# A change to a kernel

A Trainium2 kernel in raw Bass. Each change is traced through the code before it is run; then its result is given, and at the end why.

## The inputs

From the reference program:

~~~python
kernel_name = 'mk_gnn_resnorm_d2_gnn_r32_1b0e1d'
~~~

The reference program's inputs, by name, type and shape:

~~~text
x: float32 [3125, 128]
src: int32 [53125]
dst: int32 [53125]
edge_type_3: int32 [53125]
edge_weight: float32 [53125]
L0_gnn_W_self1: float32 [128, 150]
L0_gnn_W_neigh1: float32 [128, 150]
L0_gnn_b1: float32 [150]
L0_gnn_W_self2: float32 [150, 128]
L0_gnn_W_neigh2: float32 [150, 128]
L0_gnn_b2: float32 [128]
L1_gnn_W: float32 [3, 128, 128]
L1_gnn_gamma: float32 [128]
L1_gnn_beta: float32 [128]
L1_gnn_running_mean: float32 [128]
L1_gnn_running_var: float32 [128]
~~~

## The kernel

This version passes the check below. Parts that the changes do not touch are left out, as marked.

~~~python
from contextlib import ExitStack
import concourse.bass as bass
from concourse import mybir
F32 = mybir.dt.float32
F16 = mybir.dt.float16
BF16 = mybir.dt.bfloat16
I32 = mybir.dt.int32
ALU = mybir.AluOpType
ACT = mybir.ActivationFunctionType
AX = mybir.AxisListType
P = 125
SLOTS = 5
BANK = 512
ROUND = 12582912.0
# ... lines 15 to 20 stand in the diff
def gnn_block(nc, x, edges, ew, w_self1, w_neigh1, b1, w_self2, w_neigh2, b2,
              w_rel, gamma, beta, run_mean, run_var, out):
    E = edges.shape[1]
    src, dst, etype = (edges[k, 0:E] for k in range(3))
    N, F = x.shape
# ... lines 26 to 31 stand in the diff
    DTRIPS = TILES // SLOTS
    ACC = TILES * F
    BANKS = -(-ACC // BANK)
    WINDOW = P * J
    COLS = TILES * J
# ... lines 37 to 43 stand in the diff
    assert H * WEIGHT_LIMIT * (2 * F * X_LIMIT * WEIGHT_LIMIT + BIAS_LIMIT) < 65504
    assert KEYS * J <= BANK and HALF <= BANK and KEYS % 2 == 0
    with ExitStack() as ctx:
        def sb(name, shape, dt=F32):
            return ctx.enter_context(nc.sbuf_tensor(name, shape, dt))
        def sem(name):
            return ctx.enter_context(nc.semaphore(name))
        def sems(name, n=SLOTS):
            return [sem(f"{name}{k}") for k in range(n)]
        def region(name, size):
            size = -(-size // 4) * 4
            whole = sb(name, [128, size // 4])
            def cutter(start=0):
                at = [start]
                def cut(shape, dt=F32):
                    n = 1
                    for d in shape[1:]:
                        n *= d
                    words = -(-n * mybir.dt.size(dt) // 4)
                    assert at[0] + words <= size // 4, (name, shape)
                    ap = whole[0:shape[0], at[0]:at[0] + words]
                    at[0] += words
                    if dt != F32:
                        ap = ap.bitcast(dt)
                    ap = ap[:, 0:n]
                    if len(shape) == 3:
                        ap = ap.rearrange("p (a b) -> p a b", b=shape[2])
                    if len(shape) == 4:
                        ap = ap.rearrange("p (a b c) -> p a b c", b=shape[2], c=shape[3])
                    return ap
                return cut
            return cutter
# ... lines 76 to 81 stand in the diff
        DEG = BANKS * BANK
        x_sb = sb("x_sb", [P, TILES, F])
        w1s = sb("w1s", [F, H])
# ... lines 85 to 91 left out
        eps = sb("eps", [128, 1])
# ... lines 93 to 98 left out
        stats = sb("stats", [P, SLOTS, 6])
        mv = sb("mv", [P, SLOTS, 2])
        rstd = sb("rstd", [P, SLOTS])
# ... lines 102 to 108 stand in the diff
        cut = big()
        dst_all = cut([P, CHUNKS], I32)
        before_lim = cut([P, TILES])
        below = cut([P, CHUNKS])
        win = cut([P, LISTS, COLS], I32)
# ... lines 114 to 123 stand in the diff
        ones_f = cut([P, 1])
        outside_h = cut([128, 16], F16)
# ... lines 126 to 132 stand in the diff
        cut = pairs()
        src_hot = [cut([RANKS, P * w], BF16) for w in SPLIT]
# ... lines 135 to 165 stand in the diff
        g_src_i, g_dst_i, g_typ_i, g_rel_i = (cut([P, CHUNKS], I32) for _ in range(4))
        g_dst_f, g_dst_hi, g_dst_lo, g_src_f, g_typ_f, g_is_r1, g_w_sb, g_scale = (cut([P, CHUNKS]) for _ in range(8))
# ... lines 168 to 172 left out
        cut = slots()
# ... lines 174 to 176 left out
        cut = features()
        g_g_sb = cut([P, TILES, F])
        cut = pairs()
# ... lines 180 to 188 left out
        cut = big(2 * TILES * F + 12 * CHUNKS + N + P + SLOTS * (1 + F))
# ... lines 190 to 196 left out
        ident_made = sem("ident_made")
# ... lines 198 to 205 left out
        rows_saved = sem("rows_saved")
# ... lines 207 to 209 left out
        fields_ready = sem("fields_ready")
        rank_hot_ready = sem("rank_hot_ready")
        sorted_out = sem("sorted_out")
        sorted_kept = sem("sorted_kept")
# ... lines 214 to 228 left out
        g_ready = sem("g_ready")
# ... lines 230 to 236 stand in the diff
        var2_ready = sem("var2_ready")
        root2_ready = sem("root2_ready")
        x1_ready = sem("x1_ready")
        x1_kept = sem("x1_kept")
        turned2 = sem("turned2")
        cols2_ready = sem("cols2_ready")
        y_ready = sem("y_ready")
        y_kept = sem("y_kept")
        y_stored = sems("y_stored")
        place_made = sem("place_made")
        idx_ready = sem("idx_ready")
        landed = sems("landed")
# ... lines 249 to 255 stand in the diff
        out_ready = sem("out_ready")
# ... lines 257 to 262 stand in the diff
        any_idx_ready = idx_ready
        any_landed = landed
        any_onehot_ready = dst_ready
# ... lines 266 to 296 left out
        def bank(k, a=0, b=BANK):
            return ps[:, k * BANK + a:k * BANK + b]
        def nth(trip, k):
# ... lines 300 to 305 stand in the diff
                start = eng.value_load(start_i[0:1, one(t)], min_val=0, max_val=E - WINDOW)
                eng.dma_start(win[:, :, bass.ds(t * J, J)],
                              edges[:, bass.ds(start, WINDOW)].rearrange("a (p j) -> p a j", j=J)).then_inc(WIN_IN[queue], 16)
        @block.sync
        def _(sp):
# ... lines 311 to 321 left out
            sp.dma_start(b2r[:], b2.rearrange("(a f) -> a f", a=1).partition_broadcast(P)).then_inc(W_IN, 16)
            sp.wait_ge(flag_ready, 1)
            fits = sp.value_load(flag_i[0:1, 0:1], min_val=0, max_val=1)
            with sp.If(fits):
                sp.wait_ge(numbers_ready, 1)
# ... lines 327 to 332 stand in the diff
                with sp.Fori(0, DTRIPS) as i:
# ... lines 334 to 338 left out
                for k in range(SLOTS):
                    sp.wait_ge(sums2_ready, nth(DTRIPS, k))
# ... lines 341 to 355 stand in the diff
                sp.dma_start(g_typ_i[:], etype.rearrange("(p c) -> p c", p=P)).then_inc(TYPES_IN, 16)
                sp.dma_start(g_w_sb[:], ew.rearrange("(p c) -> p c", p=P)).then_inc(TYPES_IN, 16)
                sp.dma_start(g_wr[:], w_rel.rearrange("r o i -> o r i")).then_inc(WR_IN, 16)
                for k, v in enumerate((gamma, beta, run_mean, run_var)):
                    sp.dma_start(g_bn[:, k, :], v.rearrange("(a f) -> a f", a=1).partition_broadcast(P)).then_inc(any_BN_IN, 16)
# ... lines 361 to 374 left out
        def _(pool):
# ... lines 376 to 405 left out
            with pool.If(fits):
                for k in range(SLOTS):
                    pool.wait_ge(sums2_ready, nth(DTRIPS, k))
# ... lines 409 to 423 stand in the diff
                nc.gpsimd.memset(g_zeros[:], 0.0).then_inc(any_const_made, 1)
                for layer, table in enumerate((x, g_table, y_table)):
                    if layer == 1:
                        for k in range(SLOTS):
                            pool.wait_ge(any_g_stored[k], 16 * DTRIPS)
# ... lines 429 to 431 left out
                    with pool.Fori(layer * TRIPS, (layer + 1) * TRIPS) as i:
                        for k in range(SLOTS):
# ... lines 434 to 436 left out
                            pool.indirect_dma_start(
                                out=g_feat[:, k, :], out_offset=None, in_=table,
                                in_offset=bass.IndirectOffsetOnAxis(ap=g_idx[:, k:k + 1], axis=0)).then_inc(any_landed[k], 16)
        @block.scalar
        def _(act):
# ... lines 442 to 447 left out
            with act.If(fits):
                copy = lambda o, a: nc.scalar.activation(o, a, ACT.Copy)
                for k in range(SLOTS):
                    act.sem_inc(sorted_kept, 1)
                    act.sem_inc(y_kept, 1)
                act.sem_inc(blocks_kept, GROUPS)
                act.sem_inc(self_kept, 1)
                with act.Fori(0, DTRIPS) as i:
# ... lines 456 to 462 stand in the diff
                        n = min(4, TILES - 4 * g)
                        act.wait_ge(blocks_ready, t * GROUPS + g + 1)
                        copy(adj[:, one(t), 4 * g * P:(4 * g + n) * P],
                             ps[0:P, g * BANK:g * BANK + n * P].rearrange("p (a f) -> p a f", a=1)).then_inc(blocks_kept, 1)
# ... lines 467 to 472 stand in the diff
                        copy(row_x[0:P, k, :], x_sb[:, one(i * SLOTS + k), :].rearrange("p a f -> p (a f)")).then_inc(row_ready, 1)
                    for k in range(SLOTS):
                        act.wait_ge(turned, nth(i + 1, k))
                        copy(cols[:, k, :].rearrange("p (a n) -> p a n", a=2)[:, :, 0:P],
                             bank(k, 0, 256).rearrange("p (a n) -> p a n", a=2)[:, :, 0:P]).then_inc(cols_ready, 1)
                    for k in range(SLOTS):
                        act.wait_ge(h_ready, nth(i + 1, k))
                        nc.scalar.activation(row_m[:, k, 0:P], bank(k, 256, 256 + P), ACT.Relu, bias=b1a[:])
                        nc.scalar.activation(row_x[0:H2, k, 0:P], ps[0:H2, k * BANK + 384:k * BANK + 384 + P], ACT.Relu,
                                             bias=b1b[:]).then_inc(relu_done, 1)
# ... lines 483 to 488 left out
                def second(i, slots_new):
# ... lines 490 to 497 left out
                    for k in range(SLOTS):
                        act.wait_ge(y_ready, nth(i + 2, k))
                        if not slots_new:
                            act.wait_ge(y_stored[k], 16 * i)
                        copy(y_slot[:, k, :], ps[0:P, k * BANK:k * BANK + R * F]).then_inc(y_kept, 1)
# ... lines 503 to 523 stand in the diff
                        for k in range(SLOTS):
                            act.wait_ge(any_chunk_done, nth(i + 1 + TRIPS * layer, k))
                            nc.scalar.copy(g_idx[:, k:k + 1], rows[:, bass.ds(i * SLOTS + k, 1)]).then_inc(any_idx_ready, 1)
                for k in range(SLOTS):
                    act.sem_inc(any_y_kept, 1)
# ... lines 529 to 569 left out
        def _(dve):
            V = nc.vector
            steps = [0]
            def step(instruction):
                steps[0] += 1
                instruction.then_inc(dve_step, 1)
                dve.wait_ge(dve_step, steps[0])
# ... lines 577 to 616 left out
            step(V.memset(outside, 0.0))
# ... lines 618 to 628 stand in the diff
            step(V.tensor_copy(flag_row, ps[0:1, 0:2 * BANK].rearrange("p (b c) -> p b c", b=2)[:, :, 0:HALF]))
# ... lines 630 to 639 left out
            fits = dve.value_load(flag_i[0:1, 0:1], min_val=0, max_val=1)
# ... lines 641 to 647 stand in the diff
                step(V.scalar_tensor_tensor(out=dst_lo, in0=dst_lo, scalar=1.0, in1=is_in, op0=ALU.add, op1=ALU.mult))
                step(V.tensor_scalar(src_n, win_w.rearrange("p t j -> p (t j)"), 1.0, 0.5, ALU.add, ALU.mult))
                V.tensor_tensor(src_n, src_n, is_r1, ALU.mult).then_inc(dve_step, 1)
# ... lines 651 to 664 stand in the diff
                    step(V.tensor_copy(ahead[:, h * HALF:(h + 1) * HALF, 0:1],
                                       ps[0:P, (2 + h) * BANK:(2 + h) * BANK + HALF].rearrange("p (c a) -> p c a", a=1)))
                for j in range(1, J):
                    step(V.tensor_tensor(ahead[:, :, j], ahead[:, :, j - 1], marks[:, :, j - 1], ALU.add))
# ... lines 669 to 686 stand in the diff
                        dve.wait_ge((first_used, self_ready)[h], t + 1)
                        for f, hot in ((0, src_hot[h]), (1, dst_hot[h])):
                            made = V.tensor_tensor(
# ... lines 690 to 732 left out
                with dve.Fori(0, DTRIPS) as i:
                    for k in range(SLOTS):
# ... lines 735 to 750 left out
                        V.bn_aggr(mv[:, k, :], stats[:, k, :]).then_inc(var2_ready, 1)
                    for k in range(SLOTS):
                        dve.wait_ge(root2_ready, nth(i + 1, k))
                        V.reciprocal(rstd[:, k:k + 1], rstd[:, k:k + 1]).then_inc(root_inv, 1)
                        dve.wait_ge(root_inv, i * SLOTS + k + 1)
# ... lines 756 to 805 stand in the diff
                def step(instruction):
                    steps[0] += 1
                    instruction.then_inc(any_dve_step, 1)
                    dve.wait_ge(any_dve_step, steps[0])
# ... lines 810 to 910 left out
        def _(pe):
# ... lines 912 to 922 left out
            for h in range(2):
                for j in range(J):
                    last = mm(ps[0:P, (2 + h) * BANK:(2 + h) * BANK + HALF], lower, marks[:, h * HALF:(h + 1) * HALF, j],
                              start=(j == 0), stop=(j == J - 1))
            last.then_inc(buckets_counted, 1)
            pe.wait_ge(limits_checked, 1)
            mm(ps[0:1, 7 * BANK:7 * BANK + 16], ones_all, outside_h, start=True, stop=True).then_inc(limits_summed, 1)
            pe.wait_ge(flag_ready, 1)
# ... lines 931 to 937 stand in the diff
                pe.wait_ge(ranks_parts, 1)
# ... lines 939 to 954 stand in the diff
                    pe.wait_ge(sorted_kept, nth(DTRIPS + 1, k))
                with pe.Fori(0, TILES) as t:
                    for h, w in enumerate(SPLIT):
# ... lines 958 to 960 left out
                        for b in range(w):
# ... lines 962 to 970 left out
                            last = mm(ps[0:P, g * BANK + n * P:g * BANK + (n + 1) * P], s_hot[:, :, b], d_hot[:, :, b],
# ... lines 972 to 1012 left out
                with pe.Fori(0, DTRIPS) as i:
                    for k in range(SLOTS):
                        pe.wait_ge(y_kept, nth(i + 1, k))
                        for b in range(TILES):
                            last = mm(ps[0:P, k * BANK:k * BANK + 2 * F],
# ... lines 1018 to 1020 left out
                    for k in range(SLOTS):
                        pe.wait_ge(x1_ready, nth(i + 1, k))
                        nc.tensor.transpose(bank(k, 384, 384 + P), row_x[0:P, k, :], ident[0:P, 0:P]).then_inc(turned2, 1)
                    for k in range(SLOTS):
                        pe.wait_ge(cols2_ready, nth(i + 1, k))
# ... lines 1026 to 1040 stand in the diff
                    mm(acc[0:P, b * BANK:b * BANK + width], g_zeros[:], g_node_iota[:, 0:width], start=True, stop=False,
# ... lines 1042 to 1129 left out
~~~

## The check

Each version is built for the chip and then run in the instruction-level simulator with its race detector on. The run must end, and the outputs must be finite and agree with the reference within bounds. A version can fail by a data race, a semaphore race, a deadlock, NaN or inf, wrong values, a read of memory that it has not written, or a refusal by the build. The simulator fills memory that was never written with NaN and refuses most reads of bytes that still belong to an earlier tile. The race detector takes semaphore waits and drains, with what follows from them, as order. Queue order serves between TensorE's matmuls and transposes, except in the row-tile case below; on another engine it does not order a compute instruction's write after an earlier compute instruction's read, whatever the distance. It also counts as data races, when nothing orders them, two engines on one PSUM bank and 32-partition quadrant, reads included; two matmuls from different row tiles of one tiling mode into one bank and quadrant; and two Pool instructions in which different Q7 cores both read or both write the same 16 partitions, the cores being counted from each operand's start partition. A wait on an engine's compute instruction covers its earlier compute instructions. Most reads of SBUF or PSUM bytes last written under another tensor's name are refused, padding included.

## Change 1, to the kernel above

~~~diff
--- before.py
+++ after.py
@@ -15,6 +15,10 @@
 J = 19
 JP = 20
 EARLY = 14
+TYPE_STEP = 128
+WEIGHT_SCALE = 64.0
+BUILD_BANKS = 3
+LAG = 2
 RANKS = 128
 X_LIMIT, WEIGHT_LIMIT, BIAS_LIMIT, EDGE_LIMIT = 32.0, 0.2, 16.0, 500.0
 LOW = 2048.0
@@ -26,6 +30,7 @@
     H = w_self1.shape[1]
     R = w_rel.shape[0]
     LISTS = edges.shape[0]
+    GATHERED, HIGH, LOWER, FULL, DENSE = (k * BANK for k in (3, 4, 5, 6, 7))
     TILES, CHUNKS = N // P, E // P
     H2 = H - F
     TRIPS = CHUNKS // SLOTS
@@ -37,7 +42,11 @@
     KEYS = TILES + 1
     BUCKETS = KEYS * TILES
     HALF = BUCKETS // 2
+    RING = KEYS // 2
+    PAIRS = TILES // 2
     XW = 2 * F + 2
+    FIELDS = 4
+    SLOT_WORDS = (P * KEYS + TILES * FIELDS * KEYS) // 2
     SPLIT = (14, KEYS - 14)
     GROUPS = -(-TILES // 4)
     assert N == TILES * P and E == CHUNKS * P and TRIPS * SLOTS == CHUNKS and DTRIPS * SLOTS == TILES
@@ -76,6 +85,7 @@
         g_table = nc.dram_tensor("g_table", (N, F), F32).ap()
         y_table = nc.dram_tensor("y_table", (R * N, F), F32).ap()
         rows_dram = nc.dram_tensor("rows_dram", (P, COLS), I32).ap()
+        slots_dram = nc.dram_tensor("slots_dram", (RANKS, SLOT_WORDS), F32).ap()
         scales_dram = nc.dram_tensor("scales_dram", (P, 2 * COLS), F32).ap()
         ps = ctx.enter_context(nc.psum_tensor("ps", [128, 8 * BANK], F32))
         acc = ps
@@ -102,7 +112,7 @@
         big = region("big", TILES * N * 2)
         features = region("features", TILES * XW * 2)
         pairs = region("pairs", 13056)
-        slots = region("slots", 10240)
+        slots = region("slots", 11704)
         adj = big()([P, TILES, TILES * P], BF16)
         xhl = features()([P, TILES, XW], F16)
         ghl = pairs()([P, TILES, 2 * F], F16)
@@ -114,10 +124,11 @@
         win_w = cut([P, TILES, J])
         bucket = cut([P, KEYS, COLS], F16)
         before = cut([P, KEYS, COLS], F16)
-        record = cut([P, 2, KEYS * COLS], F16)
         rank_iota = cut([P, RANKS, JP], F16)
         rank_hot = cut([P, SLOTS, RANKS * JP], F16)
         rank = cut([P, TILES, JP], F16)
+        values = cut([P, FIELDS, COLS], F16)
+        record = cut([P, SLOTS, FIELDS * KEYS * JP], F16)
         lower = cut([P, P], F16)
         ident_h = cut([P, P], F16)
         ones_h = cut([P, P], F16)
@@ -126,7 +137,6 @@
         ones_all = cut([128, 1], F16)
         flag_row = cut([1, 2, HALF])
         outside = cut([128, 16])
-        cut = big(2 * CHUNKS + TILES + 5 * COLS + (4 * KEYS * COLS + RANKS * JP) // 2)
         src_n, dst_n, src_hi, src_lo, dst_hi, dst_lo, tile_of, is_in, is_self, typ_n, is_r1 = (
             cut([P, COLS]) for _ in range(11))
         rel_row = cut([P, COLS], I32)
@@ -135,31 +145,47 @@
         dst_hot = [cut([RANKS, P * w], BF16) for w in SPLIT]
         cut = slots()
         place_iota = [cut([RANKS, P, w], F16) for w in SPLIT]
-        buckets = cut([RANKS, TILES, 2 * KEYS], F16)
+        buckets = cut([RANKS, TILES, FIELDS * KEYS], F16)
+        type_part = pairs()([RANKS, TILES, KEYS], F16)
+        slots_saved_part = slots()([RANKS, SLOT_WORDS])
         x_low = pairs()([P, TILES * F])
         is_out = pairs()([128, TILES * F])
         cut = slots()
         row_x = cut([128, SLOTS, F])
         row_m = cut([128, SLOTS, F])
         cols = cut([F, SLOTS, 2 * 128])
-        low = sb("low", [P, 2, F])
+        low = cut([P, 2, F])
         ones_r = sb("ones_r", [RANKS, 1], BF16)
         cut = features()
         y_slot = cut([P, SLOTS, R * F])
         wr = cut([F, R * F])
         wrT = cut([F, R * F])
         cut = big()
+        x1hl = ghl
         rows_in = cut([P, COLS], I32)
         scales_in = cut([P, 2 * COLS])
-        idx_t = cut([P, SLOTS, J], I32)
-        feat_t = cut([P, SLOTS, J * F])
-        dst_t = cut([P, SLOTS, J * P])
+        idx_t = cut([P, 2, J], I32)
+        feat_t = cut([P, 2, J * F])
+        dst_t = cut([P, 2, J * P])
         place_f = cut([P, P])
-        z_t = cut([P, SLOTS, F])
         bn = cut([P, 4, F])
         bn_s = cut([P, F])
         bn_a = cut([P, F])
         bn_b = cut([P, F])
+        z_t = cut([P, 2, F])
+        result = cut([P, TILES, F])
+        x1_low = result.rearrange("p t f -> p (t f)")
+        slots_in = cut([RANKS, SLOT_WORDS])
+        places = [slots_in[:, a * P // 2:(a + w) * P // 2].bitcast(F16).rearrange("p (n b) -> p n b", b=w)
+                  for a, w in ((0, SPLIT[0]), (SPLIT[0], SPLIT[1]))]
+        records = slots_in[:, KEYS * P // 2:SLOT_WORDS].bitcast(F16).rearrange("p (t g) -> p t g", g=FIELDS * KEYS)
+        place_typ = [None, cut([RANKS, TILES, KEYS], F16), cut([RANKS, TILES, KEYS], F16)]
+        hots = [cut([RANKS, 5, P * w], F16) for w in SPLIT]
+        x1_self = cut([P, 2, F])
+        a02 = cut([P, RING, 2 * P], F16)
+        a1 = cut([P, RING, P])
+        sum_high = cut([F, 2 * P])
+        dense_sums = cut([F, 3, P])
         cut = big()
         g_mean_sb = cut([P, TILES, F])
         g_self_sb = cut([P, TILES, F])
@@ -230,7 +256,7 @@
         g_high = sem("g_high")
         bank_free = sem("bank_free")
         g_pairs = sem("g_pairs")
-        WR_IN, L1_IN = sem("WR_IN"), sem("L1_IN")
+        WR_IN, L1_IN, BN_IN = sem("WR_IN"), sem("L1_IN"), sem("BN_IN")
         wr_turned = sem("wr_turned")
         wr_kept = sem("wr_kept")
         sums2_ready = sem("sums2_ready")
@@ -249,7 +275,19 @@
         issued = sem("issued")
         dst_ready = sem("dst_ready")
         tile_done = sem("tile_done")
+        x1_high = sem("x1_high")
+        x1_pairs = sem("x1_pairs")
+        hots_made = sems("hots_made", 2)
+        block_built = sem("block_built")
+        block_kept = sem("block_kept")
+        block_used = sem("block_used")
+        self_copied = sem("self_copied")
+        sums_copied = sem("sums_copied")
+        sums_joined = sem("sums_joined")
+        dense_done = sem("dense_done")
         acc_read = sem("acc_read")
+        dense_read = sem("dense_read")
+        slots_saved = sem("slots_saved")
         bn_root = sem("bn_root")
         var3_ready = sem("var3_ready")
         root3_ready = sem("root3_ready")
@@ -257,6 +295,8 @@
         out_stored = sems("out_stored")
         conv_step, self_step, conv2_step, norm_step = (sem(n) for n in ("conv_step", "self_step", "conv2_step", "norm_step"))
         root_inv = sem("root_inv")
+        root_inv3 = sem("root_inv3")
+        hot1_step = sem("hot1_step")
         wait_taken = sem("wait_taken")
         EDGES_IN, TYPES_IN, any_BN_IN = sem("EDGES_IN"), sem("TYPES_IN"), sem("any_BN_IN")
         any_dve_step = sem("any_dve_step")
@@ -300,6 +340,8 @@
             return trip * SLOTS + (k + 1 - SLOTS)
         def one(t):
             return bass.ds(t, 1)
+        def previous_use(b, ring):
+            return b - ring + 1 if b >= ring else max(c for c in range(KEYS) if c % ring == b) - KEYS + 1
         def window_loads(eng, queue, first, end):
             eng.wait_ge(starts_ready, 1)
             with eng.Fori(first, end) as t:
@@ -327,6 +369,9 @@
                 sp.dma_start(rows_dram, rel_row).then_inc(rows_saved, 16)
                 sp.dma_start(scales_dram[:, 0:COLS], dst_lo).then_inc(rows_saved, 16)
                 sp.dma_start(scales_dram[:, COLS:2 * COLS], src_n).then_inc(rows_saved, 16)
+                sp.wait_ge(sorted_kept, nth(DTRIPS + 1, SLOTS - 1))
+                sp.wait_ge(ident_made, 4)
+                sp.dma_start(slots_dram, slots_saved_part).then_inc(slots_saved, 16)
                 for k in range(SLOTS):
                     sp.wait_ge(sums_ready, nth(DTRIPS, k))
                 sp.dma_start(wr.rearrange("o (r i) -> o r i", r=R), w_rel.rearrange("r o i -> o r i")).then_inc(WR_IN, 16)
@@ -341,15 +386,16 @@
                 sp.wait_ge(rows_saved, 48)
                 sp.dma_start(rows_in, rows_dram).then_inc(L1_IN, 16)
                 sp.dma_start(scales_in, scales_dram).then_inc(L1_IN, 16)
+                sp.dma_start(slots_in, slots_dram).then_inc(L1_IN, 16)
                 for k, v in enumerate((gamma, beta, run_mean, run_var)):
-                    sp.dma_start(bn[:, k, :], v.rearrange("(a f) -> a f", a=1).partition_broadcast(P)).then_inc(L1_IN, 16)
-                with sp.Fori(0, DTRIPS) as i:
-                    for k in range(SLOTS):
-                        sp.wait_ge(out_ready, nth(i + 1, k))
-                        sp.dma_start(out[bass.ds((i * SLOTS + k) * P, P), :],
-                            x_sb[:, one(i * SLOTS + k), :].rearrange("p a f -> p (a f)")).then_inc(out_stored[k], 16)
-                for k in range(SLOTS):
-                    sp.wait_ge(out_stored[k], 16 * DTRIPS)
+                    sp.dma_start(bn[:, k, :], v.rearrange("(a f) -> a f", a=1).partition_broadcast(P)).then_inc(BN_IN, 16)
+                nodes = out.rearrange("(t p) f -> p t f", p=P)
+                with sp.Fori(0, PAIRS) as q:
+                    sp.wait_ge(out_ready, q * 2 + 2)
+                    sp.dma_start(nodes[:, bass.ds(q * 2, 2), :], result[:, bass.ds(q * 2, 2), :]).then_inc(out_stored[0], 16)
+                sp.wait_ge(out_ready, TILES)
+                sp.dma_start(nodes[:, TILES - 1, :], result[:, TILES - 1, :]).then_inc(out_stored[0], 16)
+                sp.wait_ge(out_stored[0], 16 * (PAIRS + 1))
             with sp.Else():
                 sp.dma_start(g_src_i[:], src.rearrange("(p c) -> p c", p=P)).then_inc(EDGES_IN, 16)
                 sp.dma_start(g_dst_i[:], dst.rearrange("(p c) -> p c", p=P)).then_inc(EDGES_IN, 16)
@@ -409,15 +455,20 @@
                 iota(place_f, [[1, P]], base=1).then_inc(place_made, 1)
                 for k in range(SLOTS):
                     pool.wait_ge(y_stored[k], 16 * DTRIPS)
-                with pool.Fori(0, DTRIPS) as i:
-                    for k in range(SLOTS):
-                        pool.wait_ge(idx_ready, nth(i + 1, k))
-                        pool.wait_ge(tile_done, nth(i + 1, k))
-                        pool.sem_inc(issued, 1)
-                        for j in range(J):
-                            pool.indirect_dma_start(
-                                out=feat_t[:, k, j * F:(j + 1) * F], out_offset=None, in_=y_table,
-                                in_offset=bass.IndirectOffsetOnAxis(ap=idx_t[:, k, j:j + 1], axis=0)).then_inc(landed[k], 16)
+                def gather(q, u, fresh):
+                    pool.wait_ge(idx_ready, q + 1)
+                    if not fresh:
+                        pool.wait_ge(tile_done, q - 1)
+                    pool.sem_inc(issued, 1)
+                    for j in range(J):
+                        pool.indirect_dma_start(
+                            out=feat_t[:, u, j * F:(j + 1) * F], out_offset=None, in_=y_table,
+                            in_offset=bass.IndirectOffsetOnAxis(ap=idx_t[:, u, j:j + 1], axis=0)).then_inc(landed[u], 16)
+                for q in range(2):
+                    gather(q, q, True)
+                with pool.Fori(1, PAIRS // 2) as i:
+                    for u in range(2):
+                        gather(i * 2 + u, u, False)
             with pool.Else():
                 nc.gpsimd.iota(g_node_iota[:], pattern=[[1, N]], base=0, channel_multiplier=0,
                                allow_small_or_imprecise_dtypes=True).then_inc(any_const_made, 1)
@@ -456,7 +507,7 @@
                     for k in range(SLOTS):
                         act.wait_ge(sorted_out, nth(i + 2, k))
                         copy(buckets[:, one(i * SLOTS + k), :],
-                             ps[:, k * BANK:k * BANK + 2 * KEYS].rearrange("p (a f) -> p a f", a=1)).then_inc(sorted_kept, 1)
+                             ps[:, k * BANK:k * BANK + FIELDS * KEYS].rearrange("p (a f) -> p a f", a=1)).then_inc(sorted_kept, 1)
                 act.wait_ge(rows_saved, 48)
                 with act.Fori(0, TILES) as t:
                     for g in range(GROUPS):
@@ -467,6 +518,7 @@
                     act.wait_ge(self_ready, t + 2)
                     copy(self_count[:, one(t)], ps[0:P, 7 * BANK:7 * BANK + 1]).then_inc(self_kept, 1)
                 act.wait_ge(W_IN, 16 * 9)
+                act.wait_ge(slots_saved, 16)
                 with act.Fori(0, DTRIPS) as i:
                     for k in range(SLOTS):
                         act.wait_ge(g_ready, nth(i + 1, k))
@@ -503,21 +555,55 @@
                 second(0, True)
                 with act.Fori(1, DTRIPS) as i:
                     second(i, False)
-                act.wait_ge(L1_IN, 16 * 6)
+                act.wait_ge(L1_IN, 16 * 3)
+                def feed(q, u, fresh):
+                    if not fresh:
+                        act.wait_ge(tile_done, q - 1)
+                    copy(idx_t[:, u, :], rows_in[:, bass.ds((q * 2 + 1) * J, J)]).then_inc(idx_ready, 1)
+                for q in range(2):
+                    feed(q, q, True)
+                for k in range(SLOTS):
+                    act.wait_ge(x1_kept, nth(DTRIPS, k))
+                copy(x1hl[:, :, 0:F], x_sb[:]).then_inc(x1_high, 1)
+                act.wait_ge(BN_IN, 16 * 4)
                 nc.scalar.activation(bn_s, bn[:, 3, :], ACT.Sqrt, bias=eps[0:P, :]).then_inc(bn_root, 1)
-                def feed(i, k):
-                    act.wait_ge(tile_done, nth(i + 1, k))
-                    copy(idx_t[:, k, :], rows_in[:, bass.ds((i * SLOTS + k) * J, J)]).then_inc(idx_ready, 1)
-                for k in range(SLOTS):
-                    feed(0, k)
-                with act.Fori(0, DTRIPS - 1) as i:
-                    for k in range(SLOTS):
-                        feed(i + 1, k)
-                        act.wait_ge(var3_ready, nth(i + 1, k))
-                        nc.scalar.activation(rstd[:, k:k + 1], mv[:, k, 1:2], ACT.Sqrt, bias=eps[0:P, :]).then_inc(root3_ready, 1)
-                for k in range(SLOTS):
-                    act.wait_ge(var3_ready, nth(DTRIPS, k))
-                    nc.scalar.activation(rstd[:, k:k + 1], mv[:, k, 1:2], ACT.Sqrt, bias=eps[0:P, :]).then_inc(root3_ready, 1)
+                def copy_sums(q, fresh):
+                    act.wait_ge(block_used, q * KEYS + KEYS)
+                    if not fresh:
+                        act.wait_ge(dense_done, q)
+                    copy(sum_high, ps[:, HIGH:HIGH + 2 * P])
+                    nc.scalar.activation(dense_sums[:, 2, :], ps[:, FULL:FULL + P], ACT.Copy, scale=1.0 / WEIGHT_SCALE).then_inc(sums_copied, 1)
+                def roots(q):
+                    act.wait_ge(var3_ready, q * 2 + 2)
+                    nc.scalar.activation(rstd[:, 0:2], mv[:, 0:2, 1], ACT.Sqrt, bias=eps[0:P, :]).then_inc(root3_ready, 1)
+                def keep_blocks(q, u, first=False, last=False):
+                    if not first:
+                        copy_sums(q - 1, first or isinstance(q, int) and q == 1)
+                        if not last:
+                            feed_next(q, u)
+                    copy(x1_self[:, u, :], x_sb[:, one(q * 2), :].rearrange("p a f -> p (a f)")).then_inc(self_copied, 1)
+                    for b in range(KEYS):
+                        act.wait_ge(block_built, q * KEYS + b + 1)
+                        if not (first and b < RING):
+                            act.wait_ge(block_used, q * KEYS + previous_use(b, RING))
+                        at = b % RING
+                        o = b % BUILD_BANKS * BANK
+                        copy(a02[:, at, :], ps[0:P, o:o + 2 * P])
+                        copy(a1[:, at, :], ps[0:P, o + 2 * P:o + 3 * P]).then_inc(block_kept, 1)
+                        if b == 17 and not first:
+                            roots(q - 1)
+                def feed_next(q, u):
+                    if not isinstance(q, int) or 1 <= q < PAIRS - 1:
+                        feed(q + 1, 1 - u, False)
+                keep_blocks(0, 0, first=True)
+                with act.Fori(1, PAIRS // 2) as i:
+                    for u in (1, 0):
+                        keep_blocks(i * 2 - u, u)
+                keep_blocks(PAIRS - 1, 1)
+                keep_blocks(PAIRS, 0, last=True)
+                copy_sums(PAIRS, False)
+                act.wait_ge(var3_ready, TILES)
+                nc.scalar.activation(rstd[:, 0:1], mv[:, 0, 1:2], ACT.Sqrt, bias=eps[0:P, :]).then_inc(root3_ready, 1)
             with act.Else():
                 def feed(layer, rows):
                     with act.Fori(0, TRIPS) as i:
@@ -618,11 +704,11 @@
             checked = ((x_sb[:].rearrange("p t f -> p (t f)"), X_LIMIT), (w1s[:], WEIGHT_LIMIT), (w1n[:], WEIGHT_LIMIT),
                        (w2[:], WEIGHT_LIMIT), (w2t[:], WEIGHT_LIMIT), (b1a[:], BIAS_LIMIT), (b1b[:], BIAS_LIMIT),
                        (win_w.rearrange("p t j -> p (t j)"), EDGE_LIMIT))
-            for c, (values, limit) in enumerate(checked):
-                n, width = values.shape
-                step(V.tensor_scalar(is_out[0:n, 0:width], values, limit, None, ALU.is_gt, ALU.add,
+            for c, (checks, limit) in enumerate(checked):
+                n, width = checks.shape
+                step(V.tensor_scalar(is_out[0:n, 0:width], checks, limit, None, ALU.is_gt, ALU.add,
                                      accum_out=outside[0:n, 2 * c:2 * c + 1]))
-                step(V.tensor_scalar(is_out[0:n, 0:width], values, -limit, None, ALU.is_lt, ALU.add,
+                step(V.tensor_scalar(is_out[0:n, 0:width], checks, -limit, None, ALU.is_lt, ALU.add,
                                      accum_out=outside[0:n, 2 * c + 1:2 * c + 2]))
             V.tensor_copy(outside_h, outside).then_inc(limits_checked, 1)
             dve.wait_ge(buckets_counted, 1)
@@ -641,7 +727,6 @@
             with dve.If(fits):
                 for k in range(SLOTS):
                     dve.sem_inc(bank_free, 1)
-                    dve.sem_inc(acc_read, 1)
                 dve.wait_ge(WINW_IN, 16 * TILES)
                 V.scalar_tensor_tensor(out=rel_row, in0=typ_n, scalar=float(N), in1=src_n, op0=ALU.mult, op1=ALU.add)
                 V.tensor_scalar(is_r1, typ_n, 1.0, None, ALU.is_equal)
@@ -651,14 +736,13 @@
                 steps[0] += 1
                 step(V.tensor_scalar(is_r1, is_r1, -1.0, 1.0, ALU.mult, ALU.add))
                 V.tensor_tensor(src_n, src_n, is_r1, ALU.add).then_inc(numbers_ready, 1)
-                step(V.tensor_scalar(src_lo, src_lo, 1.0, None, ALU.add))
                 dve.wait_ge(numbers_ready, 1)
-                fields = record.rearrange("p f (b c) -> p f b c", c=COLS)
-                for f, v in enumerate((src_lo, dst_lo)):
-                    step(V.tensor_copy(before[:, 0, :], v))
-                    V.tensor_tensor(fields[:, f, :, :], bucket,
-                                    before[:, 0:1, :].broadcast_to([P, KEYS, COLS]), ALU.mult).then_inc(fields_ready, 1)
-                    dve.wait_ge(fields_ready, f + 1)
+                V.tensor_scalar(values[:, 0, :], src_lo, 1.0, None, ALU.add)
+                V.scalar_tensor_tensor(out=values[:, 1, :], in0=typ_n, scalar=float(TYPE_STEP), in1=dst_lo,
+                                       op0=ALU.mult, op1=ALU.add)
+                step(V.tensor_scalar(values[:, 2, :], src_n, WEIGHT_SCALE, None, ALU.mult))
+                step(V.scalar_tensor_tensor(out=values[:, 3, :], in0=src_n, scalar=WEIGHT_SCALE, in1=values[:, 2, :],
+                                            op0=ALU.mult, op1=ALU.subtract))
                 marks = bucket.rearrange("p b (t j) -> p (b t) j", j=J)
                 ahead = before.rearrange("p b (t j) -> p (b t) j", j=J)
                 for h in range(2):
@@ -669,18 +753,28 @@
                 V.tensor_tensor(before, before, bucket, ALU.mult).then_inc(ranks_parts, 1)
                 dve.wait_ge(ranks_summed, 1)
                 step(V.tensor_copy(rank[:, :, 0:J], ps[0:P, 7 * BANK:7 * BANK + COLS].rearrange("p (t j) -> p t j", j=J)))
-                dve.wait_ge(rows_saved, 48)
                 dve.wait_ge(ident_made, 2)
                 with dve.Fori(0, DTRIPS) as i:
                     for k in range(SLOTS):
                         dve.wait_ge(sorted_out, nth(i + 1, k))
                         V.tensor_tensor(rank_hot[:, k, :].rearrange("p (r j) -> p r j", j=JP), rank_iota,
                                         rank[:, one(i * SLOTS + k), :].broadcast_to([P, RANKS, JP]),
-                                        ALU.is_equal).then_inc(rank_hot_ready, 1)
+                                        ALU.is_equal)
+                        here = bass.ds((i * SLOTS + k) * J, J)
+                        V.tensor_tensor(
+                            record[:, k, :].rearrange("p (f b j) -> p f b j", b=KEYS, j=JP)[:, :, :, 0:J],
+                            bucket[:, :, here].rearrange("p (a b) j -> p a b j", a=1).broadcast_to([P, FIELDS, KEYS, J]),
+                            values[:, :, here].rearrange("p f (a j) -> p f a j", a=1).broadcast_to([P, FIELDS, KEYS, J]),
+                            ALU.mult).then_inc(rank_hot_ready, 1)
                 dve.wait_ge(ident_made, 4)
                 dve.wait_ge(pairs_ready, 1)
                 for k in range(SLOTS):
                     dve.wait_ge(sorted_kept, nth(DTRIPS + 1, k))
+                dve.wait_ge(slots_saved, 16)
+                dst_place = buckets[:, :, KEYS:2 * KEYS]
+                for r in range(2):
+                    step(V.tensor_scalar(type_part, dst_place, TYPE_STEP + 0.5, -float(TYPE_STEP), ALU.is_gt, ALU.mult))
+                    step(V.tensor_tensor(dst_place, dst_place, type_part, ALU.add))
                 with dve.Fori(0, TILES) as t:
                     for h, w in enumerate(SPLIT):
                         at = h * SPLIT[0]
@@ -756,50 +850,98 @@
                         dve.wait_ge(y_ready, nth(i + 1, k))
                         V.tensor_scalar(row_x[0:P, k, :], row_m[0:P, k, :], mv[:, k, 0:1], rstd[:, k:k + 1],
                                         ALU.subtract, ALU.mult).then_inc(x1_ready, 1)
+                dve.wait_ge(L1_IN, 16 * 3)
+                dst_typ = records[:, :, KEYS:2 * KEYS]
+                for r in (1, 2):
+                    step(V.tensor_scalar(place_typ[r], dst_typ, -float(r * TYPE_STEP), None, ALU.add))
+                def one_hots(q, h, fresh=False):
+                    w, at = SPLIT[h], h * SPLIT[0]
+                    if not fresh:
+                        dve.wait_ge(block_built, q * KEYS + (at + w - KEYS))
+                    t = one(q * 2)
+                    hot = lambda v: hots[h][:, v, :].rearrange("p (n b) -> p n b", b=w)
+                    col = lambda f: records[:, t, f * KEYS + at:f * KEYS + at + w].broadcast_to([RANKS, P, w])
+                    typ = lambda r: place_typ[r][:, t, at:at + w].broadcast_to([RANKS, P, w])
+                    V.tensor_tensor(hot(4), places[h], typ(1), ALU.is_equal).then_inc(hot1_step, 1)
+                    V.tensor_tensor(hot(0), places[h], col(0), ALU.is_equal)
+                    V.tensor_tensor(hot(1), places[h], col(1), ALU.is_equal)
+                    V.tensor_tensor(hot(2), places[h], typ(2), ALU.is_equal)
+                    dve.wait_ge(hot1_step, q * 4 + (2 * h + 1))
+                    V.tensor_tensor(hot(3), hot(4), col(2), ALU.mult).then_inc(hot1_step, 1)
+                    dve.wait_ge(hot1_step, q * 4 + (2 * h + 2))
+                    V.tensor_tensor(hot(4), hot(4), col(3), ALU.mult).then_inc(hots_made[h], 1)
+                one_hots(0, 0, True)
+                dve.wait_ge(x1_high, 1)
+                step(V.tensor_tensor(result, x_sb[:], x1hl[:, :, 0:F], ALU.subtract))
+                step(V.tensor_scalar(x1hl[:, :, F:2 * F], result, LOW, None, ALU.mult))
+                dve.sem_inc(x1_pairs, 1)
                 dve.wait_ge(bn_root, 1)
                 step(V.reciprocal(bn_s, bn_s))
                 step(V.tensor_tensor(bn_a, bn_s, bn[:, 0, :], ALU.mult))
                 step(V.tensor_tensor(bn_b, bn_a, bn[:, 2, :], ALU.mult))
                 step(V.tensor_tensor(bn_b, bn[:, 1, :], bn_b, ALU.subtract))
                 dve.wait_ge(place_made, 1)
-                for k in range(SLOTS):
-                    dve.wait_ge(x1_kept, nth(DTRIPS, k))
-                def destinations(i):
-                    for k in range(SLOTS):
-                        dve.wait_ge(tile_done, nth(i + 1, k))
-                        for j in range(J):
-                            c = (i * SLOTS + k) * J + j
-                            made = V.tensor_scalar(dst_t[:, k, j * P:(j + 1) * P], place_f, scales_in[:, one(c)],
-                                                   scales_in[:, one(c + COLS)], ALU.is_equal, ALU.mult)
-                        made.then_inc(dst_ready, 1)
-                def finish(i):
-                    for k in range(SLOTS):
-                        s = i * (5 * SLOTS) + 5 * k
-                        xt = x_sb[:, one(i * SLOTS + k), :].rearrange("p a f -> p (a f)")
-                        z = z_t[:, k, :]
-                        dve.wait_ge(tile_done, nth(i + 2, k))
-                        V.tensor_tensor(z, ps[0:P, k * BANK:k * BANK + F], xt, ALU.add).then_inc(acc_read, 1)
-                        dve.wait_ge(acc_read, nth(i + 2, k))
-                        V.tensor_tensor(z, z, bn_a, ALU.mult).then_inc(norm_step, 1)
-                        dve.wait_ge(norm_step, s + 1)
-                        V.tensor_tensor(z, z, bn_b, ALU.add).then_inc(norm_step, 1)
-                        dve.wait_ge(norm_step, s + 2)
-                        V.scalar_tensor_tensor(out=z, in0=z, scalar=0.0, in1=xt, op0=ALU.max, op1=ALU.add).then_inc(norm_step, 1)
-                        dve.wait_ge(norm_step, s + 3)
-                        V.bn_stats(stats[:, k, :], z).then_inc(norm_step, 1)
-                        dve.wait_ge(norm_step, s + 4)
-                        dve.sem_inc(wait_taken, 1)
-                        V.bn_aggr(mv[:, k, :], stats[:, k, :]).then_inc(var3_ready, 1)
-                        dve.wait_ge(root3_ready, nth(i + 1, k))
-                        V.reciprocal(rstd[:, k:k + 1], rstd[:, k:k + 1]).then_inc(norm_step, 1)
-                        dve.wait_ge(norm_step, s + 5)
-                        V.tensor_scalar(xt, z, mv[:, k, 0:1], rstd[:, k:k + 1],
+                def join_sums(q):
+                    dve.wait_ge(sums_copied, q + 1)
+                    V.scalar_tensor_tensor(out=dense_sums[:, 0:2, :].rearrange("p a n -> p (a n)"), in0=ps[:, LOWER:LOWER + 2 * P],
+                                           scalar=1.0 / LOW, in1=sum_high, op0=ALU.mult, op1=ALU.add).then_inc(sums_joined, 1)
+                def destinations(q, u, fresh=False):
+                    if not fresh:
+                        dve.wait_ge(tile_done, q - 1)
+                    for j in range(J):
+                        c = (q * 2 + 1) * J + j
+                        made = V.tensor_scalar(dst_t[:, u, j * P:(j + 1) * P], place_f, scales_in[:, one(c)],
+                                               scales_in[:, one(c + COLS)], ALU.is_equal, ALU.mult)
+                    made.then_inc(dst_ready, 1)
+                def norm_in(q, kind):
+                    s = q * 8 + 4 * kind
+                    t = q * 2 + kind
+                    xt = x_sb[:, one(t), :].rearrange("p a f -> p (a f)")
+                    z = z_t[:, kind, :]
+                    dve.wait_ge((dense_done, tile_done)[kind], q + 1)
+                    read = (dense_read, acc_read)[kind]
+                    o = (DENSE, GATHERED)[kind]
+                    V.tensor_tensor(z, ps[0:P, o:o + F], xt, ALU.add).then_inc(read, 1)
+                    dve.wait_ge(read, q + 1)
+                    V.tensor_tensor(z, z, bn_a, ALU.mult).then_inc(norm_step, 1)
+                    dve.wait_ge(norm_step, s + 1)
+                    V.tensor_tensor(z, z, bn_b, ALU.add).then_inc(norm_step, 1)
+                    dve.wait_ge(norm_step, s + 2)
+                    V.scalar_tensor_tensor(out=z, in0=z, scalar=0.0, in1=xt, op0=ALU.max, op1=ALU.add).then_inc(norm_step, 1)
+                    dve.wait_ge(norm_step, s + 3)
+                    V.bn_stats(stats[:, kind, :], z).then_inc(norm_step, 1)
+                    dve.wait_ge(norm_step, s + 4)
+                    dve.sem_inc(wait_taken, 1)
+                    V.bn_aggr(mv[:, kind, :], stats[:, kind, :]).then_inc(var3_ready, 1)
+                def norm_out(q, kinds=2):
+                    dve.wait_ge(root3_ready, q + 1)
+                    V.reciprocal(rstd[:, 0:kinds], rstd[:, 0:kinds]).then_inc(root_inv3, 1)
+                    dve.wait_ge(root_inv3, q + 1)
+                    for kind in range(kinds):
+                        V.tensor_scalar(result[:, one(q * 2 + kind), :].rearrange("p a f -> p (a f)"), z_t[:, kind, :],
+                                        mv[:, kind, 0:1], rstd[:, kind:kind + 1],
                                         ALU.subtract, ALU.mult).then_inc(out_ready, 1)
-                destinations(0)
-                with dve.Fori(0, DTRIPS - 1) as i:
-                    finish(i)
-                    destinations(i + 1)
-                finish(DTRIPS - 1)
+                def pair(q, u, last=False):
+                    join_sums(q - 1)
+                    norm_in(q - 1, 1)
+                    one_hots(q, 1)
+                    norm_in(q - 1, 0)
+                    if not last:
+                        destinations(q, u, isinstance(q, int) and q < 2)
+                    norm_out(q - 1)
+                    if not last:
+                        one_hots(q + 1, 0)
+                one_hots(0, 1, True)
+                destinations(0, 0, True)
+                one_hots(1, 0)
+                with dve.Fori(1, PAIRS // 2) as i:
+                    for u in (1, 0):
+                        pair(i * 2 - u, u)
+                pair(PAIRS - 1, 1)
+                pair(PAIRS, 0, last=True)
+                join_sums(PAIRS)
+                norm_in(PAIRS, 0)
+                norm_out(PAIRS, 1)
             with dve.Else():
                 dve.wait_ge(WINW_IN, 16 * TILES)
                 steps = [0]
@@ -931,7 +1073,7 @@
             fits = pe.value_load(flag_i[0:1, 0:1], min_val=0, max_val=1)
             with pe.If(fits):
                 for k in range(SLOTS):
-                    for credit in (sorted_out, g_ready, y_ready, tile_done):
+                    for credit in (sorted_out, g_ready, y_ready):
                         pe.sem_inc(credit, 1)
                 pe.sem_inc(first_used, 1)
                 pe.sem_inc(self_ready, 1)
@@ -939,16 +1081,14 @@
                 for b in range(KEYS):
                     last = mm(ps[0:P, 7 * BANK:7 * BANK + COLS], ident_h, before[:, b, :], start=(b == 0), stop=(b == KEYS - 1))
                 last.then_inc(ranks_summed, 1)
-                pe.wait_ge(fields_ready, 2)
-                fields = record.rearrange("p f (b c) -> p (f b) c", c=COLS)
                 with pe.Fori(0, DTRIPS) as i:
                     for k in range(SLOTS):
                         pe.wait_ge(rank_hot_ready, nth(i + 1, k))
                         pe.wait_ge(sorted_kept, nth(i + 1, k))
                         hot = rank_hot[:, k, :].rearrange("p (r j) -> p r j", j=JP)
+                        fields = record[:, k, :].rearrange("p (g j) -> p g j", j=JP)
                         for j in range(J):
-                            last = mm(bank(k, 0, 2 * KEYS), hot[:, :, j],
-                                      fields[:, :, one((i * SLOTS + k) * J + j)].rearrange("p b a -> p (b a)"),
+                            last = mm(bank(k, 0, FIELDS * KEYS), hot[:, :, j], fields[:, :, j],
                                       start=(j == 0), stop=(j == J - 1))
                         last.then_inc(sorted_out, 1)
                 for k in range(SLOTS):
@@ -1026,15 +1166,72 @@
                         mm(ps[0:P, k * BANK:k * BANK + R * F], cols[:, k, 0:P], wrT, start=True, stop=True).then_inc(y_ready, 1)
                 for k in range(SLOTS):
                     pe.wait_ge(y_kept, nth(DTRIPS + 1, k))
-                with pe.Fori(0, DTRIPS) as i:
-                    for k in range(SLOTS):
-                        pe.wait_ge(dst_ready, nth(i + 1, k))
-                        pe.wait_ge(acc_read, nth(i + 1, k))
-                        pe.wait_ge(landed[k], (i + 1) * (16 * J))
-                        for j in range(J):
-                            last = mm(ps[0:P, k * BANK:k * BANK + F], dst_t[:, k, j * P:(j + 1) * P],
-                                      feat_t[:, k, j * F:(j + 1) * F], start=(j == 0), stop=(j == J - 1))
-                        last.then_inc(tile_done, 1)
+                pe.wait_ge(self_kept, TILES + 1)
+                def dense_out(q):
+                    pe.wait_ge(sums_joined, q + 1)
+                    pe.wait_ge(sums_copied, q + 1)
+                    if not isinstance(q, int) or q > 0:
+                        pe.wait_ge(dense_read, q)
+                    for n, r in enumerate((0, 2, 1)):
+                        last = mm(ps[0:P, DENSE:DENSE + F], dense_sums[:, n, :], wrT[:, r * F:(r + 1) * F],
+                                  start=(n == 0), stop=(n == 2))
+                    last.then_inc(dense_done, 1)
+                def build(q, b, first):
+                    h = int(b >= SPLIT[0])
+                    hot = hots[h].rearrange("p v (n b) -> p (v n) b", b=SPLIT[h])[:, :, b - h * SPLIT[0]]
+                    if b in (0, SPLIT[0]):
+                        pe.wait_ge(hots_made[h], q + 1)
+                    if not (first and b < BUILD_BANKS):
+                        pe.wait_ge(block_kept, q * KEYS + previous_use(b, BUILD_BANKS))
+                    o = b % BUILD_BANKS * BANK
+                    source = hot[:, 0:P]
+                    mm(ps[0:P, o:o + 2 * P], source, hot[:, P:3 * P], start=True, stop=True)
+                    mm(ps[0:P, o + 2 * P:o + 3 * P], source, hot[:, 3 * P:4 * P], start=True, stop=False)
+                    mm(ps[0:P, o + 2 * P:o + 3 * P], source, hot[:, 4 * P:5 * P], start=False, stop=True).then_inc(block_built, 1)
+                def use(q, b, u):
+                    pe.wait_ge(block_kept, q * KEYS + b + 1)
+                    at = b % RING
+                    first, last = b == 0, b == KEYS - 1
+                    if last:
+                        high, low_ = (x1hl[:, one(q * 2), c:c + F].rearrange("p a f -> p (a f)") for c in (0, F))
+                        pe.wait_ge(self_copied, q + 1)
+                    else:
+                        high, low_ = (x1hl[:, b, c:c + F] for c in (0, F))
+                    mm(ps[:, HIGH:HIGH + 2 * P], high, a02[:, at, :], start=first, stop=last)
+                    mm(ps[:, LOWER:LOWER + 2 * P], low_, a02[:, at, :], start=first, stop=last)
+                    mm(ps[:, FULL:FULL + P], x1_self[:, u, :] if last else x_sb[:, b, :], a1[:, at, :],
+                       start=first, stop=last).then_inc(block_used, 1)
+                def dense(q, u, first=False):
+                    for b in range(KEYS + LAG):
+                        if b < KEYS:
+                            build(q, b, first)
+                        if b == LAG and not first:
+                            pe.wait_ge(sums_joined, q)
+                            pe.wait_ge(sums_copied, q)
+                        if b >= LAG:
+                            use(q, b - LAG, u)
+                        if b == 8 and not first:
+                            dense_out(q - 1)
+                def gathered(q, u, i, first=False):
+                    pe.wait_ge(dst_ready, q + 1)
+                    if not first:
+                        pe.wait_ge(acc_read, q)
+                    pe.wait_ge(landed[u], (i + 1) * (16 * J))
+                    for j in range(J):
+                        last = mm(ps[0:P, GATHERED:GATHERED + F], dst_t[:, u, j * P:(j + 1) * P],
+                                  feat_t[:, u, j * F:(j + 1) * F], start=(j == 0), stop=(j == J - 1))
+                    last.then_inc(tile_done, 1)
+                pe.wait_ge(x1_pairs, 1)
+                dense(0, 0, True)
+                gathered(0, 0, 0, True)
+                with pe.Fori(1, PAIRS // 2) as i:
+                    for u in (1, 0):
+                        dense(i * 2 - u, u)
+                        gathered(i * 2 - u, u, i - u)
+                dense(PAIRS - 1, 1)
+                gathered(PAIRS - 1, 1, PAIRS // 2 - 1)
+                dense(PAIRS, 0)
+                dense_out(PAIRS)
             with pe.Else():
                 mm = nc.tensor.matmul
                 def clear(b, width=BANK):
~~~

### Trace

1. Hunks in order.
- Constants `TYPE_STEP`, `WEIGHT_SCALE`, `BUILD_BANKS = 3`, `LAG = 2`; banks 3 to 7 named `GATHERED, HIGH, LOWER, FULL, DENSE`; `RING`, `PAIRS`, `FIELDS = 4`, `SLOT_WORDS`.
- New `slots_dram`; region `slots` grows to 11704 bytes; `values` and a per-slot `record` are cut from `big`; the overlapping `cut = big(...)` goes; `buckets` widens; `type_part`, `slots_saved_part` added; `low` moves into `slots`; a new last-phase layout of `big`.
- New semaphores, `BN_IN`, `slots_saved`, `hots_made`, `block_*`, `sums_*`, `dense_*`; helper `previous_use`.
- SP: stores `slots` to DRAM, reloads it into `slots_in`, stores `result` by pairs.
- Pool: gathers with two slots, `tile_done` credits gone.
- ScalarE: wider bucket copy, wait on `slots_saved`, block and sum copies.
- VectorE: `values`, `record` per slot, type removal from `dst_place`, `one_hots`, `pair`.
- TensorE: sort with four fields, `build`, `use`, `dense_out`, `gathered`.

2. Sizes. `SLOT_WORDS * 4 = 11704` gives 2926 words, so KEYS·(125 + 4·TILES) = 5852. With KEYS = TILES + 1, TILES = 25 gives 26·225 = 5850, which is 2925 words or 11700 bytes, not 5852. The cuts give the same: `SPLIT = (14, 12)`, `place_iota` takes 875 + 750 words, `buckets` 25·104/2 = 1300, total 2925. The old 10240 was likewise above its need, so 11704 is one spare word. `SLOT_WORDS` = 2925 and every saved word belongs to `place_iota` or `buckets`. TILES = 25, DTRIPS = 5, PAIRS = 12, RING = 13, COLS = 475.

3. Does the last layout fit `big`, 25·3125·2 bytes, 39063 words? F is 128, as `ps[:, HIGH:...]` with `high` of width F requires. Words: 475 + 950 + 38 + 4864 + 4750 + 125 + 512 + 384 + 256 + 3200 + 2925 + 650 + 4375 + 3750 + 256 + 3250 + 1625 + 250 + 375 = 33010. It fits. The first layout needs CHUNKS as well, and that sum is not formed here. `low` adds 256 words to 2560 in `slots`, within 2926.

4. Is the store to `slots_dram` ordered? SP waits `sorted_kept >= nth(6, 4) = 30`: five credits plus 25 copies. It also waits `ident_made >= 4`. VectorE rewrites `dst_place` only after `dve.wait_ge(slots_saved, 16)`, and ScalarE writes `row_x` after `act.wait_ge(slots_saved, 16)`. Both writers are held behind the read.

5. Is the reload ordered after the store? SP has no wait on `slots_saved` itself. It waits `sums2_ready` earlier, which TensorE raises in a later phase; that phase follows the `Fori(0, TILES)` builds that need VectorE's hots, made after VectorE's wait on `slots_saved`. The links of that chain lie in omitted lines, but the printed waits point to a transitive order.

6. `type_part` shares `pairs` with `is_out`, `x_low` and `src_hot`. It is written after `dve.wait_ge(pairs_ready, 1)` and each use is a `step`, before the loop that writes `src_hot`. Arithmetic: 2·128 + 125 = 381 becomes 253, then 125; type 1 with place 1 is 129 > 128.5 and becomes 1. The values are exact in fp16.

7. `record` slot k is rewritten after `sorted_out >= nth(i + 1, k)` = 5i + k + 1, which with five credits means tile 5(i−1) + k is done. Column 19 of JP is never written and never read, as `j` runs to 18. `values[:, 0:2]` are written without a step, but the step on field 2 covers them.

8. Do the gather counts match? Pool: q = 0, 1, then `Fori(1, 6)` gives q = 2..11. ScalarE feeds 0, 1, then `feed_next` for q = 1..10 feeds 2..11; q = 11 fails `1 <= q < 11` and q = 12 is last. TensorE: q = 1 has u = 1, i − u = 0, `landed[1] >= 304`; q = 2 waits `landed[0] >= 608`; q = 11 waits 6·304, the sixth gather of slot 1. `feed(q+1)` waits `tile_done >= q`, raised by `gathered(q−1)`, which precedes `dense(q)`, so no cycle forms.

9. Block rings. `previous_use(b, 3)` for b = 0, 1, 2 gives −1, 0, −2: blocks 24, 25, 23 of the previous pair, matching banks 0, 1, 2. For ring 13, b = 0 gives −12, block 13 of the previous pair. `use` lags `build` by two, inside both rings.

10. Is there a cycle through `roots(q−1)` at b = 17? It needs `var3_ready >= 2q`. VectorE runs `one_hots(q, 1)` (needs `block_built >= 26q`) and then `norm_in(q−1, 0)` (needs `dense_done >= q`, raised at b = 8). Both are met before TensorE needs `hots_made[1]` at b = 14. `one_hots(q+1, 0)` waits for 26q + 14. `hot1_step` targets q·4 + 2h + 1 fit the order (0,0), (0,1), (1,0). The pipeline advances.

11. PSUM banks. LOWER is read by `join_sums` after `sums_copied`, hence after `block_used`; TensorE restarts banks 4 to 6 after `sums_joined` and `sums_copied`. DENSE is guarded by `dense_read`, GATHERED by `acc_read`. In `build`, the second `start=True` clears the bank's bits only after the first group is finished; the Trainium skill, "PSUM — Partial Sum Buffer", states that this clears bits and leaves data. 3P = 375 fits a bank.

12. `sum_high` in `copy_sums(q)`: is the write ordered after `join_sums(q−1)` read it? The wait `dense_done >= q` follows `dense_out(q−1)`, which waited `sums_joined >= q`. Inside `Fori` q is not an int, so `fresh` is false and the first trip waits for 0, harmless.

13. `z_t`, `mv`, `rstd` on VectorE. `norm_out(q−1)` reads `z_t[:, kind]`, `mv` and `rstd`, and increments only `out_ready`, on which VectorE never waits. The next `norm_in(q, 1)` writes `z`. Is that write ordered after the read? Between them `one_hots(q+1, 0)` waits on `hot1_step`, a later VectorE instruction, which covers the earlier reads. In the last pair `one_hots` is skipped: `pair(12, 0, last=True)` ends with `norm_out(11)`, then `join_sums(12)`, then `norm_in(12, 0)` writes `z_t[:, 0, :]`. Its wait `dense_done >= 13` follows `dense_out(12)`, which waited `sums_joined >= 13`, raised by `join_sums(12)` after `norm_out(11)`. That line orders it.

14. ScalarE's `roots(q)` overwrites `rstd` after `var3_ready >= 2q + 2`, raised later than `norm_out(q−1)` on VectorE. `x1_self[:, u]` was last read in `use(q−2, 25)`, covered by `copy_sums(q−1)`'s wait on `block_used`.

15. Are the new writes into `big` ordered after the last reads of `adj`? `one_hots(0, 0)` and `place_typ` follow `L1_IN >= 48`, whose DMAs follow `sums2_ready`. `x1hl` overwrites `ghl` after the same wait. `L1_IN` now counts three DMAs and is waited in full; `BN_IN` four.

16. The removed `dve.wait_ge(rows_saved, 48)` guarded the old overlap of `rank_hot` with `src_n`; that overlap went with the removed cut. `out_stored[0]` is shared, but only the final total 208 is waited.

17. Operands. `a02` has no dtype and is fp32, while `high` and `low_` in `mm(ps[:, HIGH:...], high, a02[:, at, :])` are fp16 slices of `x1hl`. So `use` pairs an fp16 stationary operand with an fp32 moving one, where every other new matmul pairs equal types: fp32 with fp32 for FULL. Correction: the line reads `a02 = cut([P, RING, 2 * P], F16)`, so it is fp16, takes 1625 words rather than the 3250 of step 3, and the pairing is fp16 with fp16. The total falls to 31385.

18. Values. Types 0 and 2 enter as counts with the high and low parts of x1, in the order (0, 2, 1) that `dense_out` uses. Type 1 carries weight·64 in two fp16 parts; the peak is 250.5·64, about 16000, under 65504. The self block uses tile 2q.

19. Weighing. No certain fault was found; counts close on first, middle and last trips. The riskiest access is the reload of `slots_dram`, ordered through the chain ending in SP's wait on `sums2_ready` and not by a wait of SP on `slots_saved` itself. Space for the first layout and the added semaphores stay unconfirmed. A pass is forecast, with a data race as the likeliest alternative.

Verdict before the run: it passes the check (chance of passing: 57 in 100).

### Result

The version deadlocked.

~~~text
DeadlockException: Deadlock detected!
simulate(): machine quiescent with 6 timeline(s) still parked — deadlock:
  Core 0: DVE waits for an instruction of its own.
  The program has branches, so an instruction said to be still to come may never run.
  Core 0: DVE is stuck at I-3832 (TensorTensor, kernel.py:908): norm_step (Sem200) is 1 and must be >= 5. DVE I-3826 (TensorTensor, kernel.py:906) adds 1 on each pass of its loop, and DVE is stuck in that loop at I-3832; 35 more instructions would add to it.
  Core 0: ACT is stuck at I-1736 (EventSemaphore, just before kernel.py:500): block_built (Sem178) is 40 and must be >= 41. PE I-7940 (Matmult, kernel.py:1190) adds 1 on each pass of its loop, and PE is stuck in that loop at I-8078; 103 more instructions would add to it.
  Core 0: PE is stuck at I-8078 (EventSemaphore, just before kernel.py:1188): hots_made1 (Sem177) is 1 and must be >= 2. DVE I-3898 (TensorTensor, kernel.py:872) would add 1, but comes 22 instructions after I-3832, where DVE is stuck; 3 more instructions would add to it.
  Core 0: PL is stuck at I-723 (EventSemaphore, just before kernel.py:464): idx_ready (Sem165) is 3 and must be >= 4. ACT I-1613 (Activation, kernel.py:500) adds 1 on each pass of its loop, and ACT is stuck in that loop at I-1736; 16 more instructions would add to it.
  Core 0: SP is stuck at I-9758 (FusedRegOps, just before kernel.py:395): out_ready (Sem191) is 0 and must be >= 2. DVE I-4193 (TensorScalarPtr, kernel.py:921) would add 1, but comes 76 instructions after I-3832, where DVE is stuck; 8 more instructions would add to it.
~~~

## Trying a fix

The message has DVE in `norm_in` with `norm_step` at 1 and 5 required. `pair` calls `norm_in(q - 1, 1)` before `norm_in(q - 1, 0)`, but `s = q * 8 + 4 * kind` gives kind 1 the later four counts. At q - 1 = 0 the first product raises the count to 1, and the wait asks for 4 + 1. PE then lacks `hots_made1` 2, which `one_hots(1, 1)` would give, and ACT lacks `block_built` 41, which is block 14 of pair 1 (26 + 15). PL and SP follow. A repair that keeps the order of the calls and the one semaphore must number by call order: kind 1 from 8q, kind 0 from 8q + 4, yet the lone `norm_in(PAIRS, 0)` from 96. `4 * (1 - kind)` would fail that last call, so the offset belongs to the caller. The `hot1_step` targets already match their order.

~~~diff
--- before.py
+++ after.py
@@ -894,6 +894,6 @@
                                                scales_in[:, one(c + COLS)], ALU.is_equal, ALU.mult)
                     made.then_inc(dst_ready, 1)
-                def norm_in(q, kind):
-                    s = q * 8 + 4 * kind
+                def norm_in(q, kind, earlier=0):
+                    s = q * 8 + earlier
                     t = q * 2 + kind
                     xt = x_sb[:, one(t), :].rearrange("p a f -> p (a f)")
@@ -926,5 +926,5 @@
                     norm_in(q - 1, 1)
                     one_hots(q, 1)
-                    norm_in(q - 1, 0)
+                    norm_in(q - 1, 0, 4)
                     if not last:
                         destinations(q, u, isinstance(q, int) and q < 2)
~~~

Each `norm_in` adds four, so the targets now run 1 to 4 and 5 to 8 in every pair, and 97 to 100 in the last call after 96 earlier counts. Order of work and all other semaphores stay as they were, so the patch adds no access. The risk is a fault that the deadlock hid beyond the first pair, such as a race on `z_t`, `rstd` or the sums; recounting their waits showed none, so a pass is likely. Chance of passing: 85 in 100.

The patched version passed the check.

The pass confirms the cure: with the offset given by the caller, the targets follow the order of the calls, and neither overlap nor any part of the change is given up. The forecast's "1 to 4 and 5 to 8 in every pair" holds for q = 0 only; in general they are 8q + 1 to 8q + 4 and 8q + 5 to 8q + 8. The patched version was not run on a chip.

## Why change 1 failed

The rule comes from the code: where an engine waits on a semaphore that only its own instructions raise, the target may not exceed the increments issued so far. Before the change, `finish` used `s = i * (5 * SLOTS) + 5 * k`, which rose in the order of issue. A chip would hang too (not run), since no other printed line raises `norm_step`.

The trace in hindsight. No step ran `norm_step` with numbers. Step 10 checked the `hot1_step` targets against call order and concluded "The pipeline advances", but it skipped `norm_in(q - 1, 1)`, which `pair` runs before `one_hots(q, 1)`. Step 13 entered `norm_in` only for `z_t`. Both assumed that its internal waits pass. Step 19's "counts close on first, middle and last trips" was therefore false.

Step 2's "The old 10240 was likewise above its need" is also false: `row_x`, `row_m` and `cols` take 640 + 640 + 1280 = 2560 words, exactly 10240 bytes. Step 13's "increments only `out_ready`" is inexact: `norm_out` also raises `root_inv3` on its reciprocal, before the reads in question, so the ordering argument there stands. The reload of `slots_dram`, which step 19 called the riskiest access, is unchanged in the patched version, and the check accepted it.

To carry over. When a helper computes an engine's waits on its own step semaphore from its arguments, list the calls in the order the caller issues them and compare each target with the increments issued so far. Include the first call and any unpaired last call.
